# A change to a kernel

A Trainium2 kernel in raw Bass. Each change is traced through the code before it is run; then its result is given, and at the end why.

## The inputs

From the reference program:

~~~python
kernel_name = 'mk_perceiver_d1_seqx_r2_6412f3'
~~~

The reference program's inputs, by name, type and shape:

~~~text
x: float32 [1, 512, 1024]
ctx_512: float32 [1, 8192, 256]
L0_xattn_Wq: float32 [1024, 1024]
L0_xattn_Wkv_expand: float32 [2048, 256]
L0_xattn_Wout: float32 [1024, 1024]
L0_attn_w_gate: float32 [5632, 1024]
L0_attn_norm_gate: float32 [1024]
L0_attn_w_down: float32 [1024, 2816]
L0_attn_norm_down: float32 [2816]
L0_ffn_rms_weight: float32 [1024]
L0_ffn_router_w: float32 [1024, 8]
L0_ffn_w_gate: float32 [8, 1024, 512]
L0_ffn_w_up: float32 [8, 1024, 512]
L0_ffn_w_down: float32 [8, 512, 1024]
L0_ffn_sw_gate: float32 [1024, 512]
L0_ffn_sw_up: float32 [1024, 512]
L0_ffn_sw_down: float32 [512, 1024]
~~~

## The kernel

This version passes the check below. Parts that the changes do not touch are left out, as marked.

~~~python
from contextlib import ExitStack
import concourse.bass as bass
from concourse import mybir
P = 128
TOK, DM, LAT = 512, 1024, 256
NT = TOK // P
KD = DM // P
KL = LAT // P
NH, HD = 16, 64
NPAIR = NH // 2
FB, KB = 2816, 22
GC, GW = 11, 256
NE, FE, KE = 8, 512, 4
NGRP = NE + 1
RAW = 2048
NABS = 2 * GC + GC
NS = 3
MAXT = NS + (2 * TOK // P + NE - 1)
XT_TILES = MAXT + 2
HEAD = ((0, 0), (0, 1), (0, 2), (1, 0), (1, 1), (1, 2), (0, 3), (1, 3))
BLK0 = NS - 1
GATHER = (XT_TILES - BLK0) * P
# ... lines 23 to 28 left out
ZB = (0, 1, 4, 3)
NZERO = 2
WQA = 6
# ... lines 32 to 37 stand in the diff
RSQRT0 = 1597463007
HBLK = [(3, 0), (2, 512), (0, 896), (1, 1024)]
SOFF = dict(HBLK)
# ... lines 41 to 45 left out
i16, i32, u32 = mybir.dt.int16, mybir.dt.int32, mybir.dt.uint32
ALU, ACT, AX = mybir.AluOpType, mybir.ActivationFunctionType, mybir.AxisListType
def program(nc, x, ctxT, wv, wqk, wo, wbit, n_gate, n_down, n_rms, wrt, wmoe, out, rows_dram):
    es = ExitStack()
    with es:
# ... lines 51 to 55 left out
        class Region:
            def __init__(self, at):
                self.at = at
            def __call__(self, name, shape, dt):
                n = 2 if dt in (bf16, i16) else 4
                for s in shape[1:]:
                    n *= s
                t = nc.alloc_sbuf_tensor_at(name, shape, dt, offset=self.at)
# ... lines 64 to 82 left out
        RT = keep("RT", [P, 512], f32)
# ... lines 84 to 95 left out
        SW = RT[:, 28:30]
# ... lines 97 to 128 left out
        RA = [a(f"RA{j}", [P, RAW], f32) for j in range(5)]
        CTX = nc.alloc_sbuf_tensor_at("CTX", [P, KL, TOK], f32, offset=V.manual_sbuf_range[0])
        WVH = nc.alloc_sbuf_tensor_at("WVH", [P, KL, DM], f32r, offset=OTH.manual_sbuf_range[0])
        WVL = nc.alloc_sbuf_tensor_at("WVL", [P, KL, DM], f32r, offset=OTL.manual_sbuf_range[0])
        XN = [nc.alloc_sbuf_tensor_at(f"XN{t}", [P, DM], f32, offset=T.manual_sbuf_range[0])
              for t, T in enumerate((PR[0], PR[1], QH, KH))]
        w = [Region(T.manual_sbuf_range[0]) for T in (XTH, XTL, V, CTH, WQH)]
# ... lines 136 to 138 left out
        ZERO = last("ZERO", [P, DM // 2], f32)
        RX = [nc.alloc_sbuf_tensor_at(f"RX{j}", [P, RAW], f32, offset=T[0].manual_sbuf_range[0])
              for j, T in enumerate((PTH, PTL))]
        def at(name, shape, dt, offset):
            return Region(start + offset)(name, shape, dt)
        b = Region(start)
# ... lines 145 to 150 stand in the diff
        TG = [b(f"TG{s}", [P, KD, 2 * GW], bf16) for s in range(2)]
        z = Region(b.at)
        TD2 = b("TD2", [P, KB - 16, DM], bf16)
        HQT = [b(f"HQT{s}", [P, KB, P], bf16) for s in range(2)]
        ND = b("ND", [P, FB], f32)
        XQ = b("XQ", [P, KD, TOK], bf16)
        RD = b("RD", [P, RAW], f32)
        SG = [b(f"SG{t}", [P, GW], f32) for t in range(2)]
        assert b.at == RA[1].manual_sbuf_range[0]
        b.at = a.at
        SG += [b(f"SG{t}", [P, GW], f32) for t in (2, 3)]
# ... lines 162 to 164 left out
        JUNK = at("JUNK", [P, RAW], bf16, 83968)
        RB = RA[1:]
        c = Region(start)
        WH, WL = [None] * 3, [None] * 3
        WH[1:] = [c(f"WH{m}", [P, RAW * 2], f32r) for m in (1, 2)]
# ... lines 170 to 172 left out
        assert c.at == HB.manual_sbuf_range[0]
        WH[0] = c("WH0", [P, RAW * 2], f32r)
        WL[0] = c("WL0", [P, RAW * 2], f32r)
# ... lines 176 to 178 left out
        assert c.at == TG[0].manual_sbuf_range[0]
        WL[1:] = [c(f"WL{m}", [P, RAW * 2], f32r) for m in (1, 2)]
        YS = c("YS", [P, DM], f32)
        RC = RB + [c(f"RC{j}", [P, RAW], f32) for j in (4, 5)]
        H3 = c("H3", [P, NT, DM], f32)
        assert c.at == RA[1].manual_sbuf_range[0]
        HE = Region(a.at)("HE", [P, FE], f32)
# ... lines 186 to 192 stand in the diff
        H3T += [nc.alloc_sbuf_tensor_at(f"H3T{t}", [P, KD, P], f32, offset=T.manual_sbuf_range[0])
                for t, T in ((2, XG), (3, HTH))]
        g = Region(RC[0].manual_sbuf_range[0])
# ... lines 196 to 200 left out
        bank = [BK[i // 3][:, i % 3 * 512:i % 3 * 512 + 512] if i < 6 else BK[i - 4][:, :] for i in range(8)]
        S = {}
        def s(name):
            if name not in S:
                S[name] = sem(name)
            return S[name]
        for n in ("const", "v_eps", "sqrt", "ln",
                  "x_in0", "x_in1", "x_in2", "x_in3", "ctx_in", "norm_in",
# ... lines 209 to 215 stand in the diff
                  "dself",
                  "slots_m", "rows", "y_all", "m_hi", "e_in", "et_pe", "et_hi", "et_lo", "gate_pe", "up_pe", "esilu", "eh", "ht2_pe",
                  "ht_hi", "ht_lo", "y2_pe", "ys_a", "ys_d", "y_st", "fin_in0", "fin_in1", "fin_in2", "fin_in3", "fin", "out"):
# ... lines 219 to 223 left out
        in_b = [sem(f"raw_b{j}") for j in range(4)]
# ... lines 225 to 229 left out
        def three(e, dst, pairs, first, last):
            m, n = None, len(pairs)
            for i, (sh, sl, mh, ml) in enumerate(pairs):
                for j, (st, mv) in enumerate(((sh, mh), (sh, ml), (sl, mh))):
                    m = e.matmul(dst, st, mv, start=first and i == 0 and j == 0, stop=last and i == n - 1 and j == 2)
            return m
        def highs(e, dst, pairs, first=True):
            for i, (sh, mh, ml) in enumerate(pairs):
                e.matmul(dst, sh, mh, start=first and i == 0, stop=False)
                e.matmul(dst, sh, ml, start=False, stop=False)
        def lows(e, dst, pairs):
            for i, (sl, mh) in enumerate(pairs):
                m = e.matmul(dst, sl, mh, start=False, stop=i == len(pairs) - 1)
# ... lines 243 to 251 left out
        def col(k):
            return SM[:, 4 * k:4 * k + 4]
        def inv_sqrt(e, v, q, dst, sync_value):
# ... lines 255 to 257 left out
            o(e.reciprocal(dst, q))
            o(e.tensor_tensor(t, dst, dst, ALU.mult))
            o(e.tensor_tensor(t, t, v, ALU.mult))
            o(e.tensor_scalar(t, t, -0.5, 1.5, ALU.mult, ALU.add))
# ... lines 262 to 276 left out
        def layer_norm_stats(e):
# ... lines 278 to 290 left out
            e.scalar_tensor_tensor(out=col(1), in0=MV[:, :, 0:1].rearrange("p a b -> p (a b)"), scalar=-1.0,
                                   in1=col(0), op0=ALU.mult, op1=ALU.mult).then_inc(s("ln"), 1)
# ... lines 293 to 303 left out
        def _(e):
# ... lines 305 to 338 left out
            with e.Fori(5, NPAIR - 1) as c:
# ... lines 340 to 351 left out
            e.wait_ge(s("wo_d"), 1)
            sum_load(4, 3, None)
            e.wait_ge(s("wo_p"), 1)
            sum_load(3, 2, None)
            e.wait_ge(s("wo_p"), 2)
# ... lines 357 to 359 left out
            def bit_load(j, chunk, name, uses):
                e.wait_ge(s(name), uses)
                e.dma_start(RB[j][:, :], wbit[chunk]).then_inc(in_b[j], 16)
            def down_load(i, odd, waits):
                if waits is not None:
                    e.wait_ge(s("ternd"), waits)
                src = wbit[2 * GC + i] if isinstance(i, int) else \
# ... lines 367 to 402 stand in the diff
                        e.wait_ge(free_c[j], gi)
                    e.dma_start(RC[j][:, :], wmoe[bass.ds(gi * 6 + j, 1), :, :].rearrange("a p n -> p (a n)"))\
# ... lines 405 to 407 left out
            e.sem_inc(s("e_in"), 16 * NS)
            e.wait_ge(s("rows"), 1)
            e.dma_start(XG[:, :], rows_dram[P:2 * P, :]).then_inc(s("e_in"), 16)
            total = e.value_load(CNT[0:1, 31:32], min_val=NS + NE, max_val=MAXT)
            for i in range(NT - NS):
                row = e.snap((total - BLK0 + i) * P)
                e.dma_start(rows_dram[bass.ds(row, P), :], H3[:, NS + i, :]).then_inc(s("sh_rows"), 16)
            e.wait_ge(s("sh_rows"), 16 * (NT - NS))
            e.wait_ge(s("et_pe"), 2 * NS + 2)
            e.dma_start(XG[:, :], rows_dram[2 * P:3 * P, :]).then_inc(s("e_in"), 16)
            e.sem_inc(s("y_st"), 16 * (NS + 1))
            def tile(t):
                row, row2 = e.snap((t - NS) * P), e.snap((t - NS + 3) * P)
# ... lines 421 to 424 left out
            with e.Fori(1, NE) as gi:
                group_loads(gi + 1, False)
                n, t0 = group_of(e, gi)
                with e.Fori(0, n) as i:
# ... lines 429 to 433 left out
            with e.Fori(0, n) as i:
                tile(t0 + i)
            row = e.snap((total - NS) * P)
# ... lines 437 to 449 left out
        def _(e):
# ... lines 451 to 461 left out
            e.affine_select(out=TRI[:, :], in_=TRI[:, :], compare_op=ALU.is_gt, fill=0.0, base=0,
                            pattern=[[1, P]], channel_multiplier=-1).then_inc(s("const"), 1)
# ... lines 464 to 470 stand in the diff
            def w_split(c, first, second=False):
                for q, at in enumerate((slice(0, WQA * P), slice(WQA * P, STRIP))):
# ... lines 473 to 479 left out
                    e.tensor_tensor(hi.rearrange("p (a b) -> p a b", b=P), RA[0][:, at].rearrange("p (a b) -> p a b", b=P),
                                    ONEF[:, :].rearrange("p (a b) -> p a b", a=1).to_broadcast([P, (WQA, STRIP // P - WQA)[q], P]),
                                    ALU.mult).then_inc(s("wq_hi"), 1)
# ... lines 483 to 494 left out
            with e.Fori(2, NPAIR) as c:
                w_split(c, False)
                v_lo(c - 1)
            def wo_lo(m):
                e.wait_ge(s("wo_hi"), WO_ORDER.index(m) + 1)
                e.tensor_tensor(WOL[m][:, :, :], r3(RA[WO_SLOTS[m]][:, :], 2), WOH[m][:, :, :].bitcast(f32),
                                ALU.subtract).then_inc(s("wo_p"), 1)
            wo_lo(1)
# ... lines 503 to 511 stand in the diff
                e.tensor_tensor(HB[:, t, cs], HB[:, t, cs], ND[:, cs], ALU.mult).then_inc(s("hnd"), 1)
            e.wait_ge(s("nd_in"), 16)
            for t in range(NT):
                norm_down(t, t, 0, 2 * GW)
            with e.Fori(1, 4) as it:
                for t in range(NT):
                    norm_down(t, it * 4 + t, it * (2 * GW), 2 * GW)
            for t in range(NT):
# ... lines 520 to 525 stand in the diff
            for k in range(2):
                for t in range(NT):
# ... lines 528 to 534 left out
            for t in range(NT):
                for k, dst in enumerate((GA, GB)):
                    e.indirect_dma_start(dst[:, t, :], None, rows_dram[0:GATHER, :],
# ... lines 538 to 540 left out
        def _(e):
# ... lines 542 to 553 left out
            for t in range(NT):
                e.tensor_scalar(XN[t][:, :], XRES[:, t, :], col(0)[:, t:t + 1], col(1)[:, t:t + 1], ALU.mult, ALU.add)\
# ... lines 556 to 573 left out
            def q_split(c):
                e.wait_ge(s("q_hi"), c + 1)
                e.scalar_tensor_tensor(out=QL[:, :], in0=bank[6], scalar=HD ** -0.5, in1=QH[:, :].bitcast(f32),
                                       op0=ALU.mult, op1=ALU.subtract).then_inc(s("q_lo"), 1)
# ... lines 578 to 606 left out
            def wo_lo(m):
                e.wait_ge(s("wo_hi"), WO_ORDER.index(m) + 1)
                e.tensor_tensor(WOL[m][:, :, :], r3(RA[WO_SLOTS[m]][:, :], 2), WOH[m][:, :, :].bitcast(f32),
                                ALU.subtract).then_inc(s("wo_d"), 1)
# ... lines 611 to 635 left out
            def weight_scales():
                e.wait_ge(s("wsum_pe"), 1)
                o(e.tensor_scalar(MC[:, 0:1], bank[7][:, 0:1], 1.0 / (2 * FB * DM), 1e-5, ALU.mult, ALU.max))
                o(e.tensor_scalar(MC[:, 1:2], bank[7][:, 1:2], 1.0 / (FB * DM), 1e-5, ALU.mult, ALU.max))
                e.reciprocal(SW[:, :], MC[:, :]).then_inc(s("wscale"), 1)
            def gate_rows(t):
# ... lines 642 to 646 left out
                ins.then_inc(s("x2"), 1)
                e.wait_ge(s("x2"), t + 1)
# ... lines 649 to 652 left out
                o(e.scalar_tensor_tensor(out=zt[:, :], in0=XRES[:, t, :], scalar=col(1)[:, one], in1=NG[:, :],
                                         op0=ALU.add, op1=ALU.mult))
                o(e.tensor_reduce(col(6)[:, one], zt[:, :], AX.X, ALU.max, apply_absolute_value=True))
                inv_sqrt(e, col(2)[:, one], col(3)[:, one], col(5)[:, one], veps[0])
                o(e.tensor_scalar(col(7)[:, one], col(6)[:, one], col(5)[:, one], 1e-5, ALU.mult, ALU.max))
                o(e.reciprocal(col(8)[:, one], col(7)[:, one]))
                o(e.tensor_scalar(col(8)[:, one], col(8)[:, one], col(5)[:, one], 127.0, ALU.mult, ALU.mult))
                if t >= 2:
                    e.wait_ge(s("zt_pe"), t - 1)
                o(e.tensor_scalar(ZQ[t % 2][:, :].bitcast(i16), zt[:, :], col(8)[:, one], None, ALU.mult))
                e.tensor_copy(ZQ[t % 2][:, :], ZQ[t % 2][:, :].bitcast(i16)).then_inc(s("zq"), 1)
            def gate_scale(ts):
                e.tensor_scalar(col(9)[:, ts], col(7)[:, ts], MC[:, 0:1], 1.0 / 127.0, ALU.mult, ALU.mult)\
                    .then_inc(s("gscale"), 1)
# ... lines 667 to 670 left out
            e.tensor_reduce(WS[:, 0:1], ACCW[:, 0:2 * GC], AX.X, ALU.add)
            e.tensor_reduce(WS[:, 1:2], ACCW[:, 2 * GC:NABS], AX.X, ALU.add).then_inc(s("wsum"), 1)
            e.wait_ge(s("norm_in"), 32)
            weight_scales()
            gate_rows(0)
# ... lines 676 to 702 stand in the diff
                e.bn_stats(BH[:, t, bass.ds(u, 1), :].rearrange("p a b -> p (a b)"), HB[:, t, bass.ds(at, width)])\
                    .then_inc(s("hst"), 1)
            def unit_max(u, at, width):
                waits(e, ("hnd", u * 4 + 4))
# ... lines 707 to 760 stand in the diff
                e.wait_ge(s("hnd"), 20 + n + 1)
                e.tensor_reduce(AMAX[:, c - 4, t:t + 1], HB[:, t, c * GW:c * GW + GW], AX.X, ALU.max,
                                apply_absolute_value=True).then_inc(s("hmx"), 1)
            def hidden_scale(t0, n):
                two = slice(t0, t0 + n)
                e.wait_ge(s("hst"), 20 + 2 * (t0 + n))
                e.wait_ge(s("hmx"), 5 + 2 * (t0 + n))
# ... lines 768 to 774 left out
                o(e.tensor_tensor(x, mean, mean, ALU.mult))
                o(e.scalar_tensor_tensor(out=x, in0=var, scalar=1e-8, in1=x, op0=ALU.add, op1=ALU.add))
                o(e.tensor_scalar(SEED[:, two], x.bitcast(i32), 1, None, ALU.logical_shift_right))
                o(e.tensor_scalar(y.bitcast(i32), SEED[:, two], -1.0, float(RSQRT0), ALU.mult, ALU.add))
                for _ in range(3):
                    o(e.tensor_tensor(a, y, y, ALU.mult))
                    o(e.scalar_tensor_tensor(out=b, in0=a, scalar=-0.5, in1=x, op0=ALU.mult, op1=ALU.mult))
                    o(e.scalar_tensor_tensor(out=y, in0=b, scalar=1.5, in1=y, op0=ALU.add, op1=ALU.mult))
                o(e.tensor_tensor(col(13)[:, two], col(11)[:, two], y, ALU.mult))
                o(e.tensor_scalar(col(13)[:, two], col(13)[:, two], 1e-5, None, ALU.max))
                o(e.reciprocal(col(6)[:, two], col(13)[:, two]))
                e.tensor_scalar(col(8)[:, two], col(13)[:, two], MC[:, 1:2], 1.0 / 127.0, ALU.mult, ALU.mult)
                o(e.scalar_tensor_tensor(out=col(6)[:, two], in0=col(6)[:, two], scalar=127.0, in1=y, op0=ALU.mult,
                                         op1=ALU.mult))
            def hidden_integers(t):
                if t:
                    e.wait_ge(s("ht_pe"), 3 * t)
                for k0, k1 in HGRP if t == 0 else ((0, KB),):
                    at = slice(k0 * P, k1 * P)
                    o(e.tensor_scalar(HQ[:, at].bitcast(i16), HB[:, t, at], col(6)[:, t:t + 1], None, ALU.mult))
                    e.tensor_copy(HQ[:, at], HQ[:, at].bitcast(i16)).then_inc(s("hq"), 1)
            def second_residual(t):
                for q in range(2):
                    v = XRES[:, t, q * 512:q * 512 + 512]
                    e.wait_ge(s("d_pe"), 2 * t + q + 1)
                    ins = e.scalar_tensor_tensor(out=v, in0=bank[2 * (t % 2) + q], scalar=col(8)[:, t:t + 1], in1=v,
                                                 op0=ALU.mult, op1=ALU.add)
                ins.then_inc(s("x3"), 1)
# ... lines 803 to 814 left out
            def hidden(t):
                waits(e, ("esilu", t + 1), ("up_pe", t + 1))
                for q in range(2):
                    cs = slice(q * 256, q * 256 + 256)
                    e.tensor_tensor(HE[:, cs], bank[1][:, cs], SI[:, cs], ALU.mult).then_inc(s("eh"), 1)
# ... lines 820 to 844 left out
            def router_rows(t):
                one = slice(t, t + 1)
                tile_stats(e, t, 1e-6)
                e.sem_inc(s("v_eps"), 1)
                veps[0] += 1
                o(e.scalar_tensor_tensor(out=H3[:, t, :], in0=XRES[:, t, :], scalar=col(1)[:, one], in1=NR[:, :],
                                         op0=ALU.add, op1=ALU.mult))
                inv_sqrt(e, col(2)[:, one], col(3)[:, one], col(5)[:, one], veps[0])
                e.sem_inc(s("ln"), 1)
# ... lines 854 to 859 stand in the diff
            last_block(3)
            last_maximum(2)
# ... lines 862 to 872 stand in the diff
            hidden_integers(2)
            second_residual(0)
            hidden_integers(3)
            e.wait_ge(s("x3"), 1)
            e.wait_ge(s("nr_in"), 16)
            router_rows(0)
            for t in range(1, NT):
# ... lines 880 to 882 left out
                e.wait_ge(s("x3"), t + 1)
                router_rows(t)
# ... lines 885 to 889 left out
            router_evac(3)
            e.wait_ge(s("lg_pe"), 2)
# ... lines 892 to 897 stand in the diff
            o(e.tensor_copy(LG[:, :, :], bank[7][:, 0:32].rearrange("p (a b) -> p a b", a=NT)))
            for t in range(NT):
# ... lines 900 to 915 left out
            o(e.memset(CTF[:, 0:1], float(NS)))
            o(e.memset(CTF[:, 11:12], float(NS)))
# ... lines 918 to 926 left out
            for t in range(NT):
                ins = e.scalar_tensor_tensor(out=AT[:, t, :], in0=CTF[:, 11:19], scalar=float(P),
                                             in1=POS[:, 8 * t:8 * t + 8], op0=ALU.mult, op1=ALU.add)
            o(ins)
            for k in range(2):
                ins = e.tensor_tensor(SLM[:, k, :, :], AT[:, :, :], M0B[:, k, :, :], ALU.mult)
# ... lines 933 to 940 left out
            o(e.tensor_tensor(WT[:, 1, :], WT[:, 1, :], WT[:, 0, :], ALU.mult))
            for t in range(1, NS):
# ... lines 943 to 970 left out
            def routed(t, cs):
# ... lines 972 to 975 left out
                e.scalar_tensor_tensor(out=v, in0=GB[:, t, cs], scalar=WT[:, 1, t:t + 1], in1=v,
                                       op0=ALU.mult, op1=ALU.add).then_inc(s("fin"), 1)
# ... lines 978 to 984 left out
        def _(e):
            e.preload_act_table(ACT.Sqrt)
            e.wait_ge(s("ctx_in"), 16)
            e.activation(CTH[:, :, :], CTX[:, :, :], ACT.Copy).then_inc(s("ct_hi"), 1)
            for k in range(KL):
                e.wait_ge((s("wv_in"), in_a[0])[k], 16)
                e.activation(WVH[:, k, :], RA[0][:, k * DM:k * DM + DM], ACT.Copy).then_inc(s("wv_hi"), 1)
            def v_evac(n):
                t, q = divmod(n, 2)
                e.wait_ge(s("v_pe"), n + 1)
                e.activation(V[:, t, q * 512:q * 512 + 512], bank[VB[n % 4]], ACT.Copy).then_inc(s("v_ev"), 1)
# ... lines 996 to 1021 left out
            def k_split(c):
                e.wait_ge(s("k_pe"), c + 1)
                e.activation(KH[:, :], bank[7], ACT.Copy).then_inc(s("k_hi"), 1)
            def q_split(c):
                e.wait_ge(s("q_pe"), c + 1)
                e.activation(QH[:, :], bank[6], ACT.Copy, scale=HD ** -0.5).then_inc(s("q_hi"), 1)
            def values_hi(c):
                e.activation(VH[:, :, 0:3:2, :], V[:, :, bass.ds(c * P, P)].rearrange("p t (a b) -> p t a b", a=2),
                             ACT.Copy).then_inc(s("vp_hi"), 1)
# ... lines 1031 to 1038 left out
            def probs_hi(c):
                for h in range(2):
                    e.wait_ge(s("t_pe"), c * 2 + h + 1)
                    e.activation(PTH[h][:, :], STR[h][:, 0:STRIP], ACT.Copy).then_inc(s("pt_hi"), 1)
# ... lines 1043 to 1055 left out
            def wo_hi(m):
                j = WO_SLOTS[m]
                e.wait_ge(in_a[j], 16 * WO_IN[m])
                e.activation(WOH[m][:, :, :], r3(RA[j][:, :], 2), ACT.Copy).then_inc(s("wo_hi"), 1)
            def pair(c, more):
# ... lines 1061 to 1072 left out
                else:
                    wo_hi(0)
                    wo_hi(1)
# ... lines 1076 to 1079 left out
            with e.Fori(5, NPAIR - 1) as c:
# ... lines 1081 to 1083 left out
            wo_hi(3)
            probs_hi(NPAIR - 1)
            e.wait_ge(s("vp_lo"), NPAIR)
            wo_hi(2)
# ... lines 1088 to 1091 left out
            def rows_out(t):
                e.wait_ge(s("zt_pe"), t + 1)
                e.activation(XQ[:, :, t * P:t * P + P], r3(bank[ZB[t]].bitcast(bf16), 8), ACT.Copy)\
                    .then_inc(s("xq"), 1)
            def rounded(j, use):
# ... lines 1097 to 1108 stand in the diff
                e.wait_ge(s("rnd"), 2 * c + q + 1)
                e.activation(TX[c - 2][:, 4 * q:4 * q + 4, :].rearrange("p a b -> p (a b)"), RB16[j], ACT.Sign)\
                    .then_inc(s("tern_a"), 1)
            rounded(0, 0)
            root(e, col(2)[:, 0:1], col(3)[:, 0:1])
            for j in range(1, 4):
                rounded(j, 0)
            rows_out(0)
            root(e, col(2)[:, 1:2], col(3)[:, 1:2])
            rounded(0, 1)
            rounded(1, 1)
            rows_out(1)
            root(e, col(2)[:, 2:3], col(3)[:, 2:3])
            rounded(2, 1)
            rounded(3, 1)
            rows_out(2)
            e.wait_ge(s("y_tile"), NT)
            sign(2, 0)
            root(e, col(2)[:, 3:4], col(3)[:, 3:4])
# ... lines 1128 to 1135 stand in the diff
                    e.wait_ge(s("gscale"), 2)
                elif n == 0:
                    e.wait_ge(s("gscale"), 1)
                e.wait_ge(s("g_pe"), n + 2)
                if c:
# ... lines 1141 to 1188 stand in the diff
                    e.activation(HQT[t % 2][:, k0:k1, :], r3(bank[HTB[t][q]].bitcast(bf16)[:, 0:P * (k1 - k0)], k1 - k0),
                                 ACT.Copy).then_inc(s("hqt"), 1)
            def split(gi, t0, ms=(0, 1, 2), qs=(0, 1)):
                for m in ms:
                    if t0 is not None:
                        e.wait_ge(s(("gate_pe", "up_pe", "y2_pe")[m]), t0 + (m == 2))
                    for q in qs:
                        e.wait_ge(in_c[2 * m + q], gi * 16 + 16)
                        e.activation(WH[m][:, q * RAW:q * RAW + RAW], RC[2 * m + q][:, :], ACT.Copy)\
                            .then_inc(s("m_hi"), 1)
            def router_root(t):
                root(e, col(2)[:, t:t + 1], col(3)[:, t:t + 1])
            def router_scale(t):
                e.wait_ge(s("ln"), t + 2)
                e.activation(H3[:, t, :], H3[:, t, :], ACT.Copy, scale=col(5)[:, t:t + 1]).then_inc(s("h3"), 1)
            def router_rows(t):
                router_root(t)
                router_scale(t)
# ... lines 1207 to 1216 stand in the diff
            def rows_hi(t):
                for q in range(2):
                    e.wait_ge(s("et_pe"), t * 2 + q + 1)
                    e.activation(ETH[:, 4 * q:4 * q + 4, :], r3(bank[4 + q], 4), ACT.Copy).then_inc(s("et_hi"), 1)
            e.wait_ge(s("d_pe"), 2 * NT)
            split(0, None, (1,), (0,))
            rows_hi(0)
            for q in range(2):
                e.activation(H3T[0][:, 4 * q:4 * q + 4, :], r3(bank[HB3[0][q]], 4), ACT.Copy).then_inc(s("h3t_a"), 1)
            router_root(3)
            router_evac(1)
            split(0, None, (1,), (1,))
            router_scale(3)
# ... lines 1230 to 1233 left out
            def result(t):
                waits(e, ("y2_pe", t + 1), ("y_st", t * 16 + 16))
                e.activation(YS[:, 0:512], bank[2], ACT.Copy).then_inc(s("ys_a"), 1)
            def hidden(t, more=True):
                e.wait_ge(s("gate_pe"), t + 1)
                e.activation(SI[:, :], bank[0], ACT.Silu).then_inc(s("esilu"), 1)
                for q in range(2):
                    e.wait_ge(s("ht2_pe"), t * 2 + q + 1)
                    e.activation(HTH[:, 2 * q:2 * q + 2, :], r3(bank[6 + q][:, 0:256], 2), ACT.Copy)\
# ... lines 1243 to 1251 left out
            for t in range(1, NS):
                hidden(t)
            e.sem_inc(s("ys_a"), NS)
            split(1, NS)
            e.wait_ge(s("ys_d"), NS)
            e.wait_ge(s("cnt"), 1)
            with e.Fori(1, NE) as gi:
                n, t0 = group_of(e, gi)
                with e.Fori(0, n) as i:
# ... lines 1261 to 1271 left out
        def _(e):
# ... lines 1273 to 1378 left out
            e.wait_ge(s("wo_d"), 1)
            wout(0, 0, (0, 1), True, False)
            e.wait_ge(s("wo_p"), 1)
# ... lines 1382 to 1385 left out
            e.wait_ge(s("wo_d"), 2)
            wout(0, 1, (4, 5), False, False)
            wout(0, 0, (4, 5), False, False)
            e.wait_ge(s("wo_p"), 2)
# ... lines 1390 to 1402 left out
            def gate_block(weights, out, t):
                for k in range(KD):
                    m = e.matmul(bank[out], XQ[:, k, t * P:t * P + P], weights[:, k, :],
                                 start=k == 0, stop=k == KD - 1)
                m.then_inc(s("g_pe"), 1)
            def gate_group(c, p, weights, name, n):
                e.wait_ge(s(name), n)
                for t in range(NT):
# ... lines 1411 to 1435 stand in the diff
                    if t == 0 and q:
                        e.wait_ge(s("hq"), q + 1)
                    if HTW[t][q] is not None:
                        e.wait_ge(s("hqt"), HTW[t][q])
                    if t == 2 and q == 2:
                        e.wait_ge(s("h"), 8 + 36 + 5)
                    for k in range(k0, k1):
# ... lines 1443 to 1467 stand in the diff
                    e.wait_ge(s("x3"), t + 2)
                elif t == 3:
# ... lines 1470 to 1498 left out
            def rows_t(t, q, rows):
                if q == 0 and rows is None:
                    e.wait_ge(s("e_in"), t * 16 + 16)
                for k in range(4):
                    cs = slice((4 * q + k) * P, (4 * q + k + 1) * P)
                    m = e.transpose(bank[4 + q][:, k * P:k * P + P], XG[:, cs] if rows is None else rows[:, cs],
                                    IDF[:, :])
                m.then_inc(s("et_pe"), 1)
            def routing(step):
                if step == (0, 0):
                    logits(0)
                elif step == (0, 1):
# ... lines 1511 to 1619 left out
~~~

## The check

Each version is built for the chip and then run in the instruction-level simulator with its race detector on. The run must end, and the outputs must be finite and agree with the reference within bounds. A version can fail by a data race, a semaphore race, a deadlock, NaN or inf, wrong values, a read of memory that it has not written, or a refusal by the build. The simulator fills memory that was never written with NaN and refuses most reads of bytes that still belong to an earlier tile.

## Change 1, to the kernel above

~~~diff
--- before.py
+++ after.py
@@ -32,6 +32,7 @@
 HGRP = ((0, 8), (8, 16), (16, 22))
 WO_ORDER = (0, 1, 3, 2)
 TAIL = ((9, 0), (9, 1), (10, 0), (10, 1), (9, 2), (9, 3), (10, 2), (10, 3))
+DORD = (0, 1, 2, 3, 8, 9, 6, 7, 10)
 HTB = ((4, 5, 4), (4, 5, 4), (4, 5, 6), (4, 5, 6))
 HTW = ((None, None, 1), (3, None, 4), (6, 5, None), (7, 8, 9))
 MAGIC = 12582912.0
@@ -145,6 +146,10 @@
         TD1 = b("TD1", [P, 16, DM], bf16)
         TX = [nc.alloc_sbuf_tensor_at(f"TX{c}", [P, KD, 2 * GW], bf16, offset=T.manual_sbuf_range[0])
               for c, T in ((2, WOL[1]), (3, WOH[1]))]
+        def tail_gate(c, t):
+            return t - 2 if c == 10 and t >= 2 else t
+        def gate_buffer(c):
+            return TG[c % 4] if c % 4 < 2 else TX[c % 4 - 2]
         HQ = b("HQ", [P, FB], bf16)
         b.at = start + 38912
         HB = b("HB", [P, NT, FB], f32)
@@ -186,7 +191,7 @@
         RB16 = [RB[j][:, :].bitcast(i16)[:, 0:RAW] for j in range(4)]
         RD2 = nc.alloc_sbuf_tensor_at("RD2", [P, RAW], f32, offset=HQT[0].manual_sbuf_range[0])
         RD16 = RD2[:, :].bitcast(i16)[:, 0:RAW]
-        SGB = nc.alloc_sbuf_tensor_at("SGB", [P, NT, GW], f32, offset=RD.manual_sbuf_range[0])
+        RD16A = RD[:, :].bitcast(i16)[:, 0:RAW]
         r = Region(TG[0].manual_sbuf_range[0])
         NR = r("NR", [P, DM], f32)
         H3T = [r(f"H3T{t}", [P, KD, P], f32) for t in range(2)]
@@ -209,7 +214,7 @@
                   "xn", "xt_pe", "xt_hi", "xt_lo", "ct_hi", "ct_lo", "wv_hi", "wv_lo", "v_pe", "v_ev", "wv_in",
                   "wq_hi", "wq_a", "q_pe", "k_pe", "q_hi", "q_lo", "k_hi", "k_lo", "vp_hi", "vp_lo", "s_pe",
                   "nmax", "exp", "rsum", "pn", "t_pe", "pt_hi", "pt_lo", "av_pe", "ot_hi", "ot_lo",
-                  "nd_in", "nr_in", "gscale", "raw_d", "rnd_d", "rnd_o", "ternd", "hst", "hmx", "wo_hi", "wo_d", "wo_p", "x2",
+                  "nd_in", "nr_in", "gscale", "raw_d", "rnd_d", "ternd", "hst", "hmx", "wo_hi", "wo_d", "wo_p", "x2",
                   "y_tile", "hnd", "wsum", "wsum_pe", "wscale", "zq", "zt_pe", "xq",
                   "rnd", "tern_a", "tern", "g_pe", "silu", "h", "hq", "ht_pe", "hqt", "d_pe", "x3", "sh_last",
                   "h3", "h3t_pe", "h3t_a", "h3t_d", "lg_pe", "lgs", "lgt_pe", "pos_rd", "top", "e1", "pos_pe", "cnt", "slots", "scat", "zero_in", "zero",
@@ -367,36 +372,38 @@
                     wbit[bass.ds(i + 2 * GC, 1), :, :].rearrange("a p n -> p (a n)")
                 e.dma_start((RD, RD2)[odd][:, :], src).then_inc(s(("raw_d", "raw_e")[odd]), 16)
             e.wait_ge(s("wo_d"), 2)
-            down_load(0, 0, None)
             for n in range(4):
                 bit_load(n, 4 + n, "tern", 1 + n)
+            down_load(0, 0, None)
             e.wait_ge(s("y_tile"), NT)
             e.dma_start(ND[:, :], n_down.partition_broadcast(P)).then_inc(s("nd_in"), 16)
-            for n in range(2):
+            for n in range(4):
                 bit_load(n, 8 + n, "tern_a", 1 + n)
             e.wait_ge(s("zq"), NT)
             down_load(1, 1, None)
-            for n in range(2):
-                bit_load(2 + n, 10 + n, "tern_a", 3 + n)
             for n in range(4):
                 bit_load(n, 12 + n, "tern", 5 + n)
-            for i in range(2, 6):
-                down_load(i, i % 2, i - 1)
-            for n in range(4):
+            for n in range(2):
                 bit_load(n, 16 + n, "tern", 9 + n)
-                if n % 2:
-                    down_load(6 + n // 2, n // 2, 5 + n // 2)
+            down_load(2, 0, 1)
+            for n in range(2, 4):
+                bit_load(n, 16 + n, "tern", 9 + n)
+            down_load(3, 1, 2)
             for n in range(2):
                 bit_load(n, 20 + n, "tern", 13 + n)
-            down_load(8, 0, 7)
+            down_load(8, 0, 3)
             for n in range(2):
-                bit_load(2 + n, 2 * GC + 9 + n, "tern", 15 + n)
+                bit_load(2 + n, 2 * GC + 6 + n, "tern", 15 + n)
+            down_load(9, 1, 4)
+            for n in range(2):
+                bit_load(n, 2 * GC + 4 + n, "tern", 17 + n)
+            down_load(10, 0, 5)
             e.wait_ge(s("h"), 8 + 4 * GC)
             e.dma_start(NR[:, :], n_rms.partition_broadcast(P)).then_inc(s("nr_in"), 16)
             def group_loads(gi, first):
                 for j in range(6):
                     if first and j < 4:
-                        e.wait_ge(*((s("tern"), 17 + j) if j < 2 else (s("ternd"), 8 + j)))
+                        e.wait_ge(*((s("tern_a"), 5 + j) if j < 2 else (s("ternd"), DORD.index(4 + j) + 1)))
                     elif first:
                         e.wait_ge(s("d_pe"), 2 * NT)
                     else:
@@ -464,7 +471,6 @@
             e.tensor_copy(IOTA8[:, :], I8[:, 0, :]).then_inc(s("const"), 1)
             for T in (VH, VL):
                 e.memset(T[:, :, 1, :].bitcast(f32), 0.0).then_inc(s("const"), 1)
-            e.memset(ZERO[:, :], 0.0).then_inc(s("zero_in"), 1)
             def zero_rows(half):
                 src = rows_dram[bass.ds(half * (P // 2) + P * (NS - BLK0), P // 2), :]
                 e.dma_start(src.rearrange("a (u v) -> (a u) v", u=2), ZERO[:, :]).then_inc(s("zero"), 16)
@@ -503,9 +509,6 @@
             e.wait_ge(s("pn"), 2 * NPAIR)
             v_lo(NPAIR - 1)
             wo_lo(3)
-            e.wait_ge(s("zero_in"), 1)
-            for half in range(2 * (XT_TILES - NS)):
-                zero_rows(half)
             def norm_down(t, n, at, width):
                 e.wait_ge(s("hst"), n + 1)
                 cs = bass.ds(at, width)
@@ -520,6 +523,10 @@
                 norm_down(t, 16 + t, 8 * GW, GW)
             for n, (c, t) in enumerate(TAIL):
                 norm_down(t, 20 + n, c * GW, GW)
+            e.memset(ZERO[:, :], 0.0).then_inc(s("zero_in"), 1)
+            e.wait_ge(s("zero_in"), 1)
+            for half in range(2 * (XT_TILES - NS)):
+                zero_rows(half)
             e.wait_ge(s("slots"), 1)
             e.wait_ge(s("h3"), NT)
             e.wait_ge(s("zero"), 32 * (XT_TILES - NS))
@@ -676,27 +683,23 @@
             def ternary(dst, j, n):
                 e.wait_ge(s("rnd"), n + 1)
                 e.tensor_scalar(dst, RB16[j], 1.0, -1.0, ALU.min, ALU.max).then_inc(s("tern"), 1)
-            def gate_weights(p, j0, n):
+            def gate_weights(c):
+                dst = gate_buffer(c)
                 for q in range(2):
-                    ternary(TG[p][:, 4 * q:4 * q + 4, :].rearrange("p a b -> p (a b)"), j0 + q, n + q)
+                    ternary(dst[:, 4 * q:4 * q + 4, :].rearrange("p a b -> p (a b)"), 2 * (c % 2) + q, 2 * c + q)
             def down_rows(i):
                 T, k = (TD2, 2 * i - 16) if isinstance(i, int) and i >= 8 else (TD1, 2 * i)
                 return T[:, bass.ds(k, 2), :].rearrange("p a b -> p (a b)")
-            def down_own(i, n):
+            def down_clamp(i, raw):
                 at = down_rows(i)
-                e.wait_ge(s("raw_d"), n * 16 + 16)
-                e.tensor_scalar(at.bitcast(i16), RD[:, :], SW[:, 1:2], None, ALU.mult).then_inc(s("rnd_o"), 1)
-                e.wait_ge(s("rnd_o"), n + 1)
-                e.tensor_scalar(at, at.bitcast(i16), 1.0, -1.0, ALU.min, ALU.max).then_inc(s("ternd"), 1)
-            def down_clamp(i, n, raw=RD16):
-                at = down_rows(i)
-                e.wait_ge(s("rnd_d"), n + 1)
+                n = DORD.index(i)
+                e.wait_ge(s("rnd_d"), n + (1 if n < 6 else 3))
                 e.tensor_scalar(at, raw, 1.0, -1.0, ALU.min, ALU.max).then_inc(s("ternd"), 1)
             def hidden_block(c, t, n, bank_, gate=None):
                 at = bass.ds(c * GW, GW)
                 e.wait_ge(s("silu"), n + 1)
                 e.scalar_tensor_tensor(out=HB[:, t, at], in0=bank_[:, GW:2 * GW],
-                                       scalar=col(9)[:, t:t + 1], in1=SG[t][:, :] if gate is None else gate,
+                                       scalar=col(9)[:, t:t + 1], in1=SG[t if gate is None else gate][:, :],
                                        op0=ALU.mult, op1=ALU.mult).then_inc(s("h"), 1)
             def block_stats(u, t, n, at, width):
                 waits(e, ("h", n + 9))
@@ -707,54 +710,53 @@
                 e.tensor_reduce(AMAX[:, bass.ds(u, 1), :].rearrange("p a b -> p (a b)"),
                                 HB[:, :, bass.ds(at, width)], AX.X, ALU.max, apply_absolute_value=True)\
                     .then_inc(s("hmx"), 1)
-            def first_half(it):
+            def group(c):
                 for t in range(NT):
-                    hidden_block(it * 2, t, it * 8 + t, bank[t])
-            def second_half(it):
-                for t in range(NT):
-                    hidden_block(it * 2 + 1, t, it * 8 + 4 + t, bank[4 + t])
-                    block_stats(it, t, it * 8 + 4 + t, it * (2 * GW), 2 * GW)
-            def two_groups(it):
-                first_half(it)
-                gate_weights(0, 0, it * 4 + 4)
-                unit_max(it - 1, (it - 1) * (2 * GW), 2 * GW)
-                down_own(it * 2, it)
-                second_half(it)
-                gate_weights(1, 2, it * 4 + 6)
-                down_clamp(it * 2 + 1, it)
-            gate_weights(0, 0, 0)
+                    hidden_block(c, t, 4 * c + t, bank[4 * (c % 2) + t])
+                    if c % 2:
+                        block_stats(c // 2, t, 4 * c + t, (c - 1) * GW, 2 * GW)
+            def pair_max(u):
+                unit_max(u, u * (2 * GW), 2 * GW)
+            gate_weights(0)
             gate_rows(1)
-            gate_weights(1, 2, 2)
+            gate_weights(1)
             gate_rows(2)
             gate_scale(slice(0, 3))
             gate_rows(3)
             gate_scale(slice(3, 4))
             for n, (c, t) in enumerate(HEAD):
-                if n == 7:
-                    gate_weights(0, 0, 8)
                 hidden_block(c, t, n, bank[4 * c + t])
                 if c:
                     block_stats(0, t, n, 0, 2 * GW)
-            gate_weights(1, 2, 10)
-            down_own(0, 0)
-            down_clamp(1, 0)
-            first_half(1)
-            unit_max(0, 0, 2 * GW)
-            down_own(2, 1)
-            second_half(1)
-            down_clamp(3, 1)
-            with e.Fori(2, 4) as it:
-                two_groups(it)
+            gate_weights(4)
+            group(2)
+            gate_weights(5)
+            pair_max(0)
+            group(3)
+            gate_weights(6)
+            group(4)
+            gate_weights(7)
+            down_clamp(0, RD16A)
+            pair_max(1)
+            group(5)
+            gate_weights(8)
+            down_clamp(1, RD16)
+            group(6)
+            gate_weights(9)
+            down_clamp(2, RD16A)
+            pair_max(2)
+            group(7)
+            gate_weights(10)
+            down_clamp(3, RD16)
             for t in range(NT):
                 hidden_block(8, t, 32 + t, bank[t])
-                if t == NT - 1:
-                    gate_weights(0, 0, 20)
                 block_stats(4, t, 32 + t, 8 * GW, GW)
-            unit_max(3, 6 * GW, 2 * GW)
-            down_own(8, 4)
+                if t == 1:
+                    pair_max(3)
+            down_clamp(8, RD16A)
             def last_block(n):
                 c, t = TAIL[n]
-                hidden_block(c, t, 36 + n, bank[4 * (10 - c) + t], (SG[t][:, :], SGB[:, t, :])[c - 9])
+                hidden_block(c, t, 36 + n, bank[4 * (10 - c) + t], tail_gate(c, t))
                 block_stats(c - 4, t, 36 + n, c * GW, GW)
             def last_maximum(n):
                 c, t = TAIL[n]
@@ -854,6 +856,7 @@
             last_block(0)
             last_block(1)
             unit_max(4, 8 * GW, GW)
+            down_clamp(9, RD16)
             last_block(2)
             last_maximum(0)
             last_maximum(1)
@@ -862,11 +865,12 @@
             last_maximum(3)
             hidden_scale(0, 2)
             hidden_integers(0)
-            down_clamp(9, 4, RB16[2])
-            down_clamp(10, 5, RB16[3])
             hidden_integers(1)
             for n in range(4, 8):
                 last_block(n)
+            down_clamp(6, RB16[2])
+            down_clamp(7, RB16[3])
+            down_clamp(10, RD16A)
             for n in range(4, 8):
                 last_maximum(n)
             hidden_scale(2, 2)
@@ -892,6 +896,7 @@
             split(0, 1, (1,))
             split(0, 2, (0,))
             e.wait_ge(s("lg_pe"), NT)
+            e.wait_ge(s("zero"), 32 * (XT_TILES - NS))
             e.tensor_copy(HE[0:8, :], bank[7][0:8, :]).then_inc(s("lgs"), 1)
             split(0, 2, (1,))
             e.wait_ge(s("lgt_pe"), 1)
@@ -1097,12 +1102,13 @@
                 if not isinstance(use, int) or use:
                     e.wait_ge(in_b[j], use * 16)
                 e.activation(RB16[j], RB[j][:, :], ACT.Copy, scale=SW[:, 0:1]).then_inc(s("rnd"), 1)
-            def rounded_down(n):
-                e.wait_ge(s("raw_e"), n * 16 + 16)
-                e.activation(RD16, RD2[:, :], ACT.Copy, scale=SW[:, 1:2]).then_inc(s("rnd_d"), 1)
-            def rounded_last(j):
-                e.wait_ge(in_b[j], 5 * 16)
-                e.activation(RB16[j], RB[j][:, :], ACT.Copy, scale=SW[:, 1:2]).then_inc(s("rnd_d"), 1)
+            def rounded_down(raw, arrived, n):
+                e.wait_ge(arrived, n * 16)
+                e.activation(raw.bitcast(i16)[:, 0:RAW], raw, ACT.Copy, scale=SW[:, 1:2]).then_inc(s("rnd_d"), 1)
+            def sign_down(i, j, n):
+                e.wait_ge(s("rnd_d"), n)
+                e.activation(TD1[:, 2 * i:2 * i + 2, :].rearrange("p a b -> p (a b)"), RB16[j], ACT.Sign)\
+                    .then_inc(s("tern_a"), 1)
             e.wait_ge(s("wscale"), 1)
             def sign(c, j):
                 q = j % 2
@@ -1128,8 +1134,8 @@
             sign(2, 1)
             sign(3, 2)
             sign(3, 3)
-            e.wait_ge(s("zero"), 32 * (XT_TILES - NS))
             e.preload_act_table(ACT.Silu)
+            rows_out(3)
             def head_block(n):
                 c, t = HEAD[n]
                 if t == 3:
@@ -1141,48 +1147,57 @@
                     e.wait_ge(s("h"), 9 + HEAD.index((0, t)))
                 e.activation(SG[t][:, :], bank[4 * c + t][:, 0:GW], ACT.Silu, scale=col(9)[:, t:t + 1])\
                     .then_inc(s("silu"), 1)
-            for n in range(3):
-                head_block(n)
-            rows_out(3)
-            for n in range(3, 6):
+            for n in range(7):
                 head_block(n)
             rounded(0, 2)
+            head_block(7)
             rounded(1, 2)
-            for n in range(6, 8):
-                head_block(n)
-            rounded(2, 2)
-            rounded(3, 2)
-            rounded_down(0)
-            def gate_block(n, t, bank_):
+            def gate_block(c, t):
+                n = 4 * c + t
                 waits(e, ("g_pe", n + 2), ("h", n + 5))
-                e.activation(SG[t][:, :], bank_[:, 0:GW], ACT.Silu, scale=col(9)[:, t:t + 1]).then_inc(s("silu"), 1)
-            def gate_group(c, p):
-                for t in range(NT):
-                    gate_block(4 * c + t, t, bank[4 * p + t])
-            gate_group(2, 0)
-            rounded_down(1)
-            gate_group(3, 1)
-            with e.Fori(2, 4) as it:
-                for j in (0, 1):
-                    rounded(j, it + 1)
-                gate_group(it * 2, 0)
-                for j in (2, 3):
-                    rounded(j, it + 1)
-                rounded_down(it)
-                gate_group(it * 2 + 1, 1)
-            for j in (0, 1):
-                rounded(j, 5)
-            gate_group(8, 0)
-            e.wait_ge(s("ternd"), 9)
+                e.activation(SG[t][:, :], bank[4 * (c % 2) + t][:, 0:GW], ACT.Silu, scale=col(9)[:, t:t + 1])\
+                    .then_inc(s("silu"), 1)
+            def group(c):
+                j, use = 2 * ((c + 3) % 2), (c + 3) // 2
+                gate_block(c, 0)
+                gate_block(c, 1)
+                rounded(j, use)
+                gate_block(c, 2)
+                gate_block(c, 3)
+                rounded(j + 1, use)
+            group(2)
+            group(3)
+            rounded_down(RD[:, :], s("raw_d"), 1)
+            group(4)
+            rounded_down(RD2[:, :], s("raw_e"), 1)
+            group(5)
+            rounded_down(RD[:, :], s("raw_d"), 2)
+            group(6)
+            rounded_down(RD2[:, :], s("raw_e"), 2)
+            group(7)
+            rounded_down(RD[:, :], s("raw_d"), 3)
+            gate_block(8, 0)
+            gate_block(8, 1)
+            rounded_down(RD2[:, :], s("raw_e"), 3)
+            gate_block(8, 2)
+            gate_block(8, 3)
+            rounded_down(RB[0][:, :], in_b[0], 6)
             for n, (c, t) in enumerate(TAIL):
-                if n == 4:
-                    rounded_last(2)
-                    rounded_last(3)
                 e.wait_ge(s("g_pe"), 36 + n + 2)
                 if c == 9:
                     e.wait_ge(s("h"), 8 + 32 + t + 1)
-                e.activation((SG[t][:, :], SGB[:, t, :])[c - 9], bank[4 * (10 - c) + t][:, 0:GW], ACT.Silu,
-                             scale=col(9)[:, t:t + 1]).then_inc(s("silu"), 1)
+                else:
+                    e.wait_ge(s("h"), 8 + 36 + TAIL.index((9, t) if t < 2 else (10, t - 2)) + 1)
+                e.activation(SG[tail_gate(c, t)][:, :], bank[4 * (10 - c) + t][:, 0:GW], ACT.Silu, scale=col(9)[:, t:t + 1])\
+                    .then_inc(s("silu"), 1)
+                if n == 1:
+                    rounded_down(RB[1][:, :], in_b[1], 6)
+                elif n == 3:
+                    sign_down(4, 0, 7)
+                elif n == 4:
+                    rounded_down(RB[2][:, :], in_b[2], 5)
+                elif n == 6:
+                    rounded_down(RB[3][:, :], in_b[3], 5)
             def hidden_t(t):
                 for q, (k0, k1) in enumerate(HGRP):
                     e.wait_ge(s("ht_pe"), 3 * t + q + 1)
@@ -1207,10 +1222,14 @@
             def router_evac(t):
                 e.wait_ge(s("h3t_pe"), 2 * t - 1)
                 e.activation(H3T[t][:, 0:4, :], r3(bank[HB3[t][0]], 4), ACT.Copy).then_inc(s("h3t_a"), 1)
-            for t in range(3):
-                hidden_t(t)
-            router_rows(0)
+            hidden_t(0)
+            rounded_down(RD[:, :], s("raw_d"), 4)
+            sign_down(5, 1, 8)
+            hidden_t(1)
+            hidden_t(2)
+            router_root(0)
             hidden_t(3)
+            router_scale(0)
             router_rows(1)
             split(0, None, (0,))
             router_rows(2)
@@ -1411,25 +1430,25 @@
                     e.wait_ge(s("h"), 4 * c + t + 1)
                     gate_block(weights, 4 * p + t, t)
             for n, (c, t) in enumerate(HEAD):
-                if n == 6:
+                if n == 5:
                     rows_t(3)
                 if c == 0:
                     e.wait_ge(s("xq"), t + 1)
                 if n in (0, 3):
                     e.wait_ge(s("tern"), 2 * c + 2)
                 gate_block(TG[c], 4 * c + t, t)
-            e.wait_ge(s("h"), 9 + HEAD.index((0, 3)))
             for c in (2, 3):
-                gate_group(c, c % 2, TX[c - 2], "tern_a", 2 * c - 2)
-            with e.Fori(2, 4) as it:
-                gate_group(it * 2, 0, TG[0], "tern", it * 4 - 2)
-                gate_group(it * 2 + 1, 1, TG[1], "tern", it * 4)
-            gate_group(8, 0, TG[0], "tern", 14)
+                e.wait_ge(s("tern_a"), 2 * c - 2)
+                for t in range(NT):
+                    e.wait_ge(s("h"), 9 + HEAD.index((c - 2, t)))
+                    gate_block(gate_buffer(c), 4 * (c % 2) + t, t)
+            for c in range(4, 9):
+                gate_group(c, c % 2, gate_buffer(c), "tern", 2 * c - 2)
             for n, (c, t) in enumerate(TAIL):
                 if t == 0:
                     e.wait_ge(s("tern"), 16 + 2 * (c - 9))
                 e.wait_ge(s("h"), 37 + t if c == 9 else 41 + t)
-                gate_block(TG[10 - c], 4 * (10 - c) + t, t)
+                gate_block(gate_buffer(c), 4 * (10 - c) + t, t)
             def hidden_t(t):
                 e.wait_ge(s("hq"), t + 3 if t else 1)
                 for q, (k0, k1) in enumerate(HGRP):
@@ -1443,25 +1462,41 @@
                         m = e.transpose(bank[HTB[t][q]].bitcast(bf16)[:, (k - k0) * P:(k - k0 + 1) * P],
                                         HQ[:, k * P:k * P + P], IDB[:, :])
                     m.then_inc(s("ht_pe"), 1)
+            def down_part(t, q, k0, k1):
+                for k in range(k0, k1):
+                    m = e.matmul(bank[2 * (t % 2) + q], HQT[t % 2][:, k, :],
+                                 (TD1[:, k, :] if k < 16 else TD2[:, k - 16, :])[:, q * 512:q * 512 + 512],
+                                 start=k == 0, stop=k == KB - 1)
+                return m
+            def down_group(t, g):
+                e.wait_ge(s("hqt"), 3 * t + g + 1)
+                k0, k1 = HGRP[g]
+                for q in range(2):
+                    m = down_part(t, q, k0, k1)
+                    if g == 2:
+                        m.then_inc(s("d_pe"), 1)
             hidden_t(0)
-            for t in range(NT):
-                if t:
-                    e.wait_ge(s("hqt"), 3 * t + 3)
-                    e.wait_ge(*((s("x3"), t - 1) if t >= 2 else (s("h"), 8 + 44)))
+            e.wait_ge(s("h"), 8 + 36 + 4)
+            e.wait_ge(s("ternd"), 4)
+            down_group(0, 0)
+            hidden_t(1)
+            e.wait_ge(s("h"), 8 + 44)
+            down_group(1, 0)
+            e.wait_ge(s("tern_a"), 6)
+            e.wait_ge(s("ternd"), 8)
+            down_group(0, 1)
+            down_group(1, 1)
+            e.wait_ge(s("ternd"), 9)
+            down_group(0, 2)
+            hidden_t(2)
+            down_group(1, 2)
+            for t in (2, 3):
+                e.wait_ge(s("hqt"), 3 * t + 3)
+                e.wait_ge(s("x3"), t - 1)
                 for q in range(2):
-                    if t == 0 and q == 1:
-                        e.wait_ge(s("h"), 8 + 36 + 4)
-                    for k in range(KB):
-                        if t == 0 and q == 0 and k % 8 == 0:
-                            e.wait_ge(s("hqt"), k // 8 + 1)
-                        if t == 0 and q == 0 and k % 2 == 0:
-                            e.wait_ge(s("ternd"), k // 2 + 1)
-                        m = e.matmul(bank[2 * (t % 2) + q], HQT[t % 2][:, k, :],
-                                     (TD1[:, k, :] if k < 16 else TD2[:, k - 16, :])[:, q * 512:q * 512 + 512],
-                                     start=k == 0, stop=k == KB - 1)
-                    m.then_inc(s("d_pe"), 1)
-                    if q == 0 and t + 1 < NT:
-                        hidden_t(t + 1)
+                    down_part(t, q, 0, KB).then_inc(s("d_pe"), 1)
+                    if t == 2 and q == 0:
+                        hidden_t(3)
             def router_t(t):
                 e.wait_ge(s("h3"), t + 1)
                 if t in (1, 2):
~~~

### Trace

1. Hunks in order.
 - DORD added. `gate_buffer` maps gate chunk c to TG or TX, and `tail_gate` gives the SG slot of a tail block. SGB is dropped and RD16A is an i16 view of RD.
 - Semaphore `rnd_o` goes.
 - Sync: the order and waits of the bit and down loads change (RB0-3, RD, RD2), as do the first group_loads waits.
 - Pool: the ZERO memset and the zero_rows DMAs move behind the tail norm_down calls.
 - DVE: gate_weights(c), down_clamp and group are unrolled; a wait on `zero` precedes the HE copy.
 - ACT: the `zero` wait goes; rows_out(3), rounded_down and sign_down are placed anew.
 - PE: rows_t(3) comes one block earlier, groups are unrolled, the down product is split by HGRP.

2. Gate ternary counts. DVE runs gate_weights for c = 0,1,4,5,6,7,8,9,10, so `tern` reaches 2,4,6,8,10,12,14,16,18. PE waits `2 * c - 2` for c 4..8, i.e. 6..14, then 16 and 18 in the tail. `rnd` follows chunk order: c=4 needs 9 and 10, the next two after the eight of c 0..3. These agree.

3. RB slots. RB0 receives 4, 8, 12, 16, 20 and down row 4, so in_b[0] ends at 96. ACT's group(c) gives use 2,3,3,4,4,5 for c 2..7, that is weights 5,6,7,8,9,10; `in_b[0], 6` is 96. RB2 receives 6, 10, 14, 18 and down row 6: 80, matching `in_b[2], 5`. From chunk 12 on, each of these overwrites waits on the clamp of its former chunk: 12 on tern 5 (c=4), 16 on 9 (c=6), 18 on 11 (c=7), 20 on 13 (c=8), down 6 on 15 (c=9), down 4 on 17 (c=10).

4. Down counts. ACT increments rnd_d in the order 0,1,2,3,8,9 (1..6), 4 (7), 5 (8), 6 (9), 7 (10), 10 (11). down_clamp waits n+1 for n<6 and n+3 after: row 6 has n=6, so 9; row 7, 10; row 10, 11. `ternd` order 0,1,2,3,8,9,6,7,10 is DVE's order. RD takes rows 0,2,8,10 behind ternd 1,3,5; RD2 takes 1,3,9 behind 2,4. raw_d runs to 4 and raw_e to 3, as ACT asks. group_loads waits 7 and 8 for RB2 and RB3, and tern_a 5 and 6 for RB0 and RB1, which sign_down reads.

5. Does the blocking sync queue form a cycle? rounded(2,4) in ACT's group(6) needs chunk 18, behind `down_load(2, 0, 1)`, hence clamp(0), which DVE issues before group(5) and which needs only rnd_d 1, set after ACT's group(3). rounded_down(RD2, raw_e 2) after group(6) needs load 3 behind ternd 2, and clamp(1) precedes DVE's group(6). raw_e 3 between (8,1) and (8,2) needs ternd 4, and clamp(3) precedes block 8. No cycle here.

6. SG reuse. Tail slots are 0,1,0,1,2,3,0,1. (10,0) waits `8 + 36 + 0 + 1` = 45, the completion of (9,0); (10,2) waits 47, that of (10,0). Tail c=9 waits block 8. hidden_block uses the same tail_gate index.

7. Gate buffers. c=4 overwrites TG0 after all HEAD blocks; c=6 overwrites TX0 after DVE's group(2); c=8 TG0 after group(4); c=10 TX0 after group(6). Each hidden block follows silu, which follows g_pe, so the PE reads are over. TX0 is now live to the tail. Does WOL[1] overlay TD1, TD2 or HQ? The lines placing WOL[1] and WOH[1] are left out, so this cannot be settled.

8. HEAD. rows_t(3) writes bank 3 before n=5, gate (1,2); gate (0,3) in bank 3 comes at n=6 behind xq 4. ACT's rows_out(3) now precedes all head blocks: it needs zt_pe 4, so zq 4 and PE gates 0..4, which wait only for xq and tern. DVE's gate_rows(3) needs root 3, issued earlier on ACT. It proceeds. c=2 and c=3 wait per t on the h of the same bank (9 + index of (c-2,t)); this replaces the removed single wait.

9. ZERO. The removed ACT `zero` wait suggests that ZERO lies under something ACT writes. SG[2], SG[3] (2 x 1024 B) and HE (2048 B) start at a.at, and ZERO is 2048 B. Is a zero DMA now racing with SG? The memset follows norm_down of tail n=7, which waits hst 28; that block_stats waits h 52, so every SG read is complete. HE's first printed write comes after the new `e.wait_ge(s("zero"), 32 * (XT_TILES - NS))` on DVE. Pool's zero DMAs wait for nothing of DVE beyond hst, so no cycle. Scatter still waits on `zero`. Closed, as far as aliases are printed.

10. Tail across engines. DVE's hidden_integers(1) waits ht_pe 3; PE hidden_t(0) q=2 waits hqt 1; ACT gets there after tail n=7, which waits h 48 = last_block(3), already issued by DVE before hidden_scale(0, 2). DVE's clamp(10) waits rnd_d 11, issued by ACT after hidden_t(0); ACT needs ht_pe 3, already available. last_block(4..7) precedes the clamps. No cycle.

11. Down product. down_group(0,0) uses k 0..7 (rows 0..3, ternd 4) in banks 0 and 1 after h 48, i.e. (10,0) and (10,1) consumed. down_group(1,0) uses banks 2 and 3 after h 52. Groups 1 wait tern_a 6 (rows 4, 5) and ternd 8 (rows 6, 7); group 2 waits ternd 9 (rows 8, 9, 10). Open accumulations lie in separate banks, and the transposes between use 4, 5 and 6. The Trainium skill's PSUM page confines the first-matmul clear to one 2 KiB bank, so no partial sum is lost.

12. HQT reuse. ACT writes HQT[0] for t=2 after ht_pe 7, whose transposes PE issues after down_group(0,2). The TensorE page states that matmuls complete in program order, so those reads are over. HQT[1] for t=3 follows hidden_t(3), after down_group(1,2). RD2 lies under HQT; clamp(9) precedes hidden_integers(0), hence hq and ht_pe.

13. d_pe order is (0,0),(0,1),(1,0),(1,1),(2,0)...: second_residual waits 2t+q+1, matching. ACT's router_root(0) comes before hidden_t(3). It needs DVE's router_rows(0), after hidden_integers(3), which waits ht_pe 9. PE hidden_t(2) needs hqt 6 at most and h 49, so it finishes without ACT's root. PE t=2 needs hqt 9, given before the root. No cycle. RD's last read, clamp(10), precedes the H3 writes that overlay it on the same DVE queue, with x3 and hidden_scale between.

14. Weighing: every printed count, slot and cycle closes. The riskiest new access is the c=10 weights in TX0 up to the tail; its readers close through h and g_pe, but its placement under other tiles is unseen. Next is ZERO, closed by the hst 28 chain and DVE's new wait. The forecast is a pass, the residue being a race through an unseen alias.

Verdict before the run: it passes the check (chance of passing: 74 in 100).

### Result

The version passed the check. It also gave the right result on a Trainium2 chip.

## Why change 1 passed

A near version deadlocked:

~~~text
DeadlockException: Deadlock detected!
simulate(): machine quiescent with 36 timeline(s) still parked — deadlock:
  core 0 I-1546: parked on SemWait { wait: SyncWait { sync_type: semaphore, id: 170, ant_name: Some("ht_pe"), wait_mode: sem_ge_imm, wait_value: Some(3), wait_reg: None }, receive_overhead_ns: 7 }
  core 0 I-2696: parked on SemWait { wait: SyncWait { sync_type: semaphore, id: 168, ant_name: Some("h"), wait_mode: sem_ge_imm, wait_value: Some(49), wait_reg: None }, receive_overhead_ns: 8 }
[cut]
~~~

From that version to this one (the hunks that bear on the fault; one other is left out):

~~~diff
--- before.py
+++ after.py
@@ -147,4 +147,6 @@
         TX = [nc.alloc_sbuf_tensor_at(f"TX{c}", [P, KD, 2 * GW], bf16, offset=T.manual_sbuf_range[0])
               for c, T in ((2, WOL[1]), (3, WOH[1]))]
+        def tail_gate(c, t):
+            return t - 2 if c == 10 and t >= 2 else t
         def gate_buffer(c):
             return TG[c % 4] if c % 4 < 2 else TX[c % 4 - 2]
@@ -694,9 +696,9 @@
                 e.wait_ge(s("rnd_d"), n + (1 if n < 6 else 3))
                 e.tensor_scalar(at, raw, 1.0, -1.0, ALU.min, ALU.max).then_inc(s("ternd"), 1)
-            def hidden_block(c, t, n, bank_):
+            def hidden_block(c, t, n, bank_, gate=None):
                 at = bass.ds(c * GW, GW)
                 e.wait_ge(s("silu"), n + 1)
                 e.scalar_tensor_tensor(out=HB[:, t, at], in0=bank_[:, GW:2 * GW],
-                                       scalar=col(9)[:, t:t + 1], in1=SG[t][:, :],
+                                       scalar=col(9)[:, t:t + 1], in1=SG[t if gate is None else gate][:, :],
                                        op0=ALU.mult, op1=ALU.mult).then_inc(s("h"), 1)
             def block_stats(u, t, n, at, width):
@@ -755,5 +757,5 @@
             def last_block(n):
                 c, t = TAIL[n]
-                hidden_block(c, t, 36 + n, bank[4 * (10 - c) + t])
+                hidden_block(c, t, 36 + n, bank[4 * (10 - c) + t], tail_gate(c, t))
                 block_stats(c - 4, t, 36 + n, c * GW, GW)
             def last_maximum(n):
@@ -1186,6 +1188,6 @@
                     e.wait_ge(s("h"), 8 + 32 + t + 1)
                 else:
-                    e.wait_ge(s("h"), 8 + 36 + TAIL.index((9, t)) + 1)
-                e.activation(SG[t][:, :], bank[4 * (10 - c) + t][:, 0:GW], ACT.Silu, scale=col(9)[:, t:t + 1])\
+                    e.wait_ge(s("h"), 8 + 36 + TAIL.index((9, t) if t < 2 else (10, t - 2)) + 1)
+                e.activation(SG[tail_gate(c, t)][:, :], bank[4 * (10 - c) + t][:, 0:GW], ACT.Silu, scale=col(9)[:, t:t + 1])\
                     .then_inc(s("silu"), 1)
                 if n == 1:
~~~

The near version broke in the tail. DVE must finish `hidden_integers(1)` before it issues `last_block(4)`, the step that brings `h` to 49. That call waits for `ht_pe` 3, so PE must finish the third part of `hidden_t(0)`, which waits for `hqt` 1. ACT gives `hqt` 1 only after its whole TAIL loop.

In the near version ACT's block (10,2) waited for `8 + 36 + TAIL.index((9, t)) + 1`, that is 49, because it reused the gate slot of (9,2). ACT then waits for DVE, DVE for PE and PE for ACT. The message shows waits on `ht_pe` 3 and `h` 49. These are likely DVE's and ACT's: PE has a wait for `h` 49 too, but only in `hidden_t(2)`, behind the part that is stuck.

This version places (10,2) and (10,3) in SG[0] and SG[1] through `tail_gate`. Their waits become `(10, t - 2)`, giving 47 and 48. Those counts come from `last_block(2)` and `last_block(3)`, which DVE issues before `hidden_scale(0, 2)`. DVE reads the same slot through `tail_gate(c, t)`, so writer and reader agree. The rule comes from the code's wait values and queue order; the message shows two of the cycle's three waits, and PE's wait for `hqt` 1 is not in the part printed.

The trace in hindsight. The forecast was right. Step 10 decided it: ACT reaches `hidden_t` after waiting for `h` 48, already issued by DVE; step 6 had the slot order and the 47. 

Step 7 left open where WOL[1] and WOH[1] lie, and step 9 where ZERO lies, both on left-out lines. The pass, with the race detector on, shows no reported conflict there in the simulator. The chip run gave the right result, which supports the values but does not prove every order.

To carry over. When a buffer is shared by a tail whose consumer queue has other work in between, check that each reuse wait asks only for a count that the consumer issues before it waits, through any other engine, on the waiting engine's later output.
